# A change to a kernel

A Trainium2 kernel in Tile. Each change is traced through the code before it is run; then its result is given, and at the end why.

## The inputs

The reference program's inputs, by name, type and shape:

~~~text
L0_attn_x: float32 [32, 512, 256]
L0_attn_dn_g: float32 [256]
L0_attn_dn_b: float32 [256]
L0_attn_gates_w: float32 [256, 768]
L0_attn_gates_b: float32 [768]
L0_attn_lr_w: float32 [256, 1]
L0_attn_lr_b: float32 [1]
L0_attn_out_w: float32 [256, 256]
L0_attn_out_b: float32 [256]
L0_attn_mn_g: float32 [256]
L0_attn_mn_b: float32 [256]
L0_attn_w1: float32 [256, 256]
L0_attn_b1: float32 [256]
L0_attn_w2: float32 [256, 256]
L0_attn_b2: float32 [256]
L0_ffn_w_gate: int32 [768, 256]
L0_ffn_w_up: int32 [768, 256]
L0_ffn_w_down: int32 [256, 768]
~~~

## The kernel

This version passes the check below. Parts that the changes do not touch are left out, as marked.

~~~python
from contextlib import ExitStack
import concourse.bass as bass
import concourse.tile as tile
from concourse import mybir
from concourse.bass import ts
from concourse.masks import make_identity
from concourse._compat import with_exitstack
F32 = mybir.dt.float32
I32 = mybir.dt.int32
AF = mybir.ActivationFunctionType
ALU = mybir.AluOpType
AX = mybir.AxisListType
P = 128
B = 32
EPS = 1e-5
WSCALE = 1.0 / 127.0
# ... lines 17 to 39 left out
):
    nc = tc.nc
    N, T, C = x.shape
    HID = w_gate.shape[0]
    NT = T // P
    NF = C // P
# ... lines 46 to 54 stand in the diff
    make_identity(nc, ident)
    half = const.tile([P, NS * NT], F32)
# ... lines 57 to 70 stand in the diff
        return t
# ... lines 72 to 89 stand in the diff
            self.gen, self.rate, self.owed = gen, weight / cols, 0.0
            self.over = False
            sides.append(self)
        def run(self, cols):
            self.owed += cols * self.rate
            while self.owed > 0.0 and not self.over:
                w = next(self.gen, self)
                self.over = w is self
                self.owed -= 1.0 if w is None or self.over else w
        def finish(self):
            for _ in self.gen:
                pass
            self.over = True
            if self in sides:
                sides.remove(self)
    def spend(cols):
        for side in sides:
            side.run(cols)
# ... lines 108 to 115 left out
    GC = 3 * C + 1
# ... lines 117 to 119 left out
    lT = const.tile([P, NF, C], F32, name="lT")
    rv = const.tile([P, NF, C], F32, name="rv")
    wl = const.tile([P, C], F32, name="wl")
    obrow = const.tile([P, C], F32, name="obrow")
    sel = const.tile([1, P], F32, name="sel")
# ... lines 125 to 136 stand in the diff
            self.dng = by_feature(dn_g, "dng", nc.sync)
            self.glast = const.tile([P, 1], F32, name="glast")
            nc.sync.dma_start(self.glast, dn_g[C - 1 : C].partition_broadcast(P))
            self.put = wk.tile([P, NF, P], F32, tag="rhs", name="put", bufs=4)
            nc.gpsimd.memset(self.put, 0.0)
            nc.gpsimd.tensor_copy(self.put[:, :, LAST:P], self.dnb.unsqueeze(2))
        def load(self, lo_, hi_):
# ... lines 144 to 159 left out
        def fold(self, lo_, hi_):
            cut = slice(lo_, hi_)
            pb = ps_f.tile([P, 512], F32, tag="mm", name=f"pbias_{lo_}")
            pb = pb[:, : hi_ - lo_]
            for f in range(NF):
                nc.tensor.matmul(
                    pb, lhsT=self.put[:, f, :], rhs=self.gw[f][:, cut],
# ... lines 167 to 178 left out
            nc.vector.tensor_tensor(
                self.wt[NF - 1][:, cut], self.wt[NF - 1][:, cut], pb, ALU.add
            )
        def keys(self):
            self.fold(*CUTS[0])
# ... lines 184 to 190 stand in the diff
                    nc.tensor.transpose(
                        pt[:, ts(f, P)], self.wt[f][:, lo_ + o * P : lo_ + (o + 1) * P], ident
                    )
                nc.scalar.copy(dst[:, o, :], pt[:, :C])
            return dst
        def product(self, dst, leftT, right, name):
            pp = ps_f.tile([P, NF, C], F32, tag="mm", name=f"p{name}")
# ... lines 198 to 204 left out
        def rest(self):
# ... lines 206 to 208 left out
            kT_ = self.turned(C, "wkT")
# ... lines 210 to 216 left out
            pl = ps_f.tile([P, C], F32, tag="mm", name="pwl")
            for f in range(NF):
# ... lines 219 to 221 left out
                nc.tensor.matmul(
                    pl[:, ts(f, P)], lhsT=ones, rhs=spread_[:, f, :], start=True, stop=True
                )
            nc.scalar.copy(wl, pl)
# ... lines 226 to 255 stand in the diff
        for c in range(NT):
            nc.vector.bn_stats(st[:, c, :], src[:, c, :])
            nc.vector.bn_aggr(mv[:, c, :], st[:, c, :])
            yield
        return mv
    def rsqrt(dst, src):
        nc.gpsimd.tensor_tensor(dst, src, neghalf[:, : src.shape[1]], ALU.pow)
    class Norm:
        def __init__(self, src, tag):
            self.src, self.tag = src, tag
            self.st = small.tile(
                [P, NT, nc.vector.BN_STATS_DIM], F32, tag="bnst", name=f"bnst_{tag}"
            )
            self.mv = small.tile(
                [P, NT, nc.vector.BN_AGGR_DIM], F32, tag="bnmv", name=f"bnmv_{tag}"
            )
        def measure(self, c):
            for i in (c, c + 1):
                nc.vector.bn_stats(self.st[:, i, :], self.src[:, i, :])
            for i in (c, c + 1):
                nc.vector.bn_aggr(self.mv[:, i, :], self.st[:, i, :])
            if c + 2 == NT:
                ve = small.tile([P, NT], F32, tag="ve", name=f"ve_{self.tag}")
# ... lines 279 to 292 stand in the diff
        return m.rearrange("p (c g i) -> p g c i", g=NB, c=NT)
    def to_features(src, dst, tag):
        for f in range(NF):
            pt = ps_f.tile([P, 512], F32, tag="mm", name=f"tp_{tag}_{f}")
            for c in range(NT):
                nc.tensor.transpose(pt[:, ts(c, P)], src[:, c, ts(f, P)], ident)
            nc.scalar.copy(grouped(dst[:, f, :]), natural(pt))
        spend(T)
    class Turn:
# ... lines 302 to 309 stand in the diff
            )
            for g in range(NB):
                nc.sync.dma_start(
                    self.way[:, :, g, :].rearrange("q i t -> i q t"),
                    self.blocks[g * B : (g + 1) * B].rearrange("i q c t -> i q (c t)"),
                )
        def fetch(self, dst):
            nc.sync.dma_start(dst, self.way.rearrange("(f q) i g t -> (q i) f (g t)", f=NF))
    def spread(m):
        return m.unsqueeze(1).to_broadcast([P, NT, P])
# ... lines 320 to 329 stand in the diff
            out=vv[:, 1, :], in0=vv[:, 0, :], scalar=EPS, in1=mv[:, :, 1],
            op0=ALU.mult, op1=ALU.add,
        )
        rr = small.tile([P, 2, NT], F32, tag="rr", name=f"rr_{n}")
        rsqrt(rr.rearrange("p a t -> p (a t)"), vv.rearrange("p a t -> p (a t)"))
# ... lines 335 to 345 stand in the diff
        nc.vector.tensor_scalar(left, left, 1.0 / C, None, ALU.mult)
        both = small.tile([P, NT], F32, tag="both", name=f"both_{n}")
        nc.vector.tensor_tensor(both, rr[:, 0, :], rr[:, 1, :], ALU.mult)
        s.r2 = small.tile([P, 2, NT], F32, tag="r2", name=f"r2_{n}", bufs=5)
# ... lines 350 to 353 left out
        for c in range(NT):
            nc.vector.tensor_scalar(
                s.a[:, c, :], s.a[:, c, :], left[:, c : c + 1], rr[:, 0, c : c + 1],
                ALU.subtract, ALU.mult,
            )
# ... lines 359 to 369 stand in the diff
                yield
            t.fetch(s.ag)
        yield
    def rates(s):
        n = s.n
        s.lr = small.tile([P, NT], F32, tag="lr", name=f"lr_{n}", bufs=5)
        for c in range(NT):
            junk = wk.tile([P, C], F32, tag="junk", name=f"jl_{n}_{c}", bufs=1)
            nc.vector.tensor_tensor_reduce(
                out=junk, in0=s.a[:, c, :], in1=wl, scale=1.0, scalar=0.0,
                op0=ALU.mult, op1=ALU.add, accum_out=s.lr[:, c : c + 1],
            )
            yield
        nc.vector.tensor_tensor(s.lr, s.lr, s.r2[:, 0, :], ALU.mult)
        yield
    def to_keys(s):
        to_features(s.a, s.ag, f"a{s.n}")
# ... lines 387 to 394 stand in the diff
                pk, lhsT=wa[:, f, ts(o, P)], rhs=s.ag[:, f, :],
                start=(f == 0), stop=(f == NF - 1),
            )
        nc.scalar.copy(natural(s.kT[:, o, :]), grouped(pk))
        nc.scalar.copy(natural(s.aT[:, o, :]), grouped(s.ag[:, o, :]))
        spend(NF * 512)
    def gram(s, j):
        n = s.n
        if j == 0:
            s.gd = wk.tile([P, NT, P], F32, tag="gd", name=f"gd_{n}", bufs=2)
            s.go = {}
        w = (NT - j) * P
        pg = ps_a.tile([P, 512], F32, tag="mm", name=f"pg_{n}_{j}")
        for f in range(NF):
            nc.tensor.matmul(
                pg[:, :w], lhsT=s.kT[:, f, ts(j, P)], rhs=s.kT[:, f, j * P :],
                start=(f == 0), stop=(f == NF - 1),
            )
# ... lines 413 to 421 stand in the diff
        s.gs = s.gs.rearrange("p b a r -> p b (a r)")
# ... lines 423 to 429 stand in the diff
        for slot, s in enumerate(seqs):
            for j in range(NT):
                junk = wk.tile([P, C], F32, tag="junk", name=f"js_{s.n}_{j}", bufs=1)
                nc.vector.tensor_tensor_reduce(
                    out=junk[:, :P], in0=s.gd[:, j, :], in1=ident, scale=1.0, scalar=0.0,
# ... lines 435 to 441 left out
        yield
        for slot, s in enumerate(seqs):
            s.kn = kn[:, slot, :]
            nc.vector.tensor_tensor(s.kn, s.kn, s.r2[:, 0, :], ALU.mult)
# ... lines 446 to 459 stand in the diff
        nc.vector.tensor_scalar(ndi, di, -1.0, None, ALU.mult)
        nc.vector.tensor_tensor(
# ... lines 462 to 499 stand in the diff
        nc.vector.transpose(x[quarter[1], :, 2, :], s.yb[quarter[1]])
        s.rhs = wk.tile([P, C], F32, tag="rhs", name=f"rhs_{n}_0", bufs=4)
        nc.vector.tensor_scalar(s.rhs, s.a[:, 0, :], s.kn[:, 0:1], None, ALU.mult)
        yield
        pw = ps_a.tile([P, NT, 2, B], F32, tag="mm", name=f"pw_{n}_32")
# ... lines 505 to 513 left out
        py = ps_a.tile([P, NT, B], F32, tag="mm", name=f"py_{n}_32")
# ... lines 515 to 523 left out
        pw = ps_a.tile([P, NT, 2, B], F32, tag="mm", name=f"pw_{n}_64")
# ... lines 525 to 536 left out
        py = ps_a.tile([P, NT, 2 * B], F32, tag="mm", name=f"py_{n}_64")
# ... lines 538 to 540 left out
                start=True, stop=True,
            )
        nc.vector.tensor_copy(y[upper, :, lower], py[upper])
        yield
# ... lines 545 to 551 stand in the diff
            if i == 0:
                rhs = s.rhs
            else:
                rhs = wk.tile([P, C], F32, tag="rhs", name=f"rhs_{n}_{i}", bufs=4)
                pr = ps_a.tile([P, C], F32, tag="mm", name=f"pr_{n}_{i}")
# ... lines 557 to 561 left out
                nc.vector.scalar_tensor_tensor(
                    out=rhs, in0=s.a[:, i, :], scalar=s.kn[:, i : i + 1], in1=pr,
                    op0=ALU.mult, op1=ALU.subtract,
                )
                yield
            pu = ps_a.tile([P, C], F32, tag="mm", name=f"pu_{n}_{i}")
# ... lines 568 to 574 stand in the diff
        for o in range(NF):
            for c in range(nk):
                nc.tensor.matmul(
                    s.pp[:, o, :], lhsT=lhs[:, c, ts(o, P)], rhs=rhs[:, c, :],
# ... lines 579 to 582 left out
    def gather(s):
        yield from contract(s, s.dp, s.a, NT, "f")
        s.fT = wk.tile([P, NF, C], F32, tag="fz", name=f"fT_{s.n}", bufs=4)
        nc.scalar.copy(s.fT, s.pp)
        nc.gpsimd.tensor_copy(s.a[:, :, C - 1 : C], s.hlast)
    def through_values(s):
        yield from contract(s, s.fT, rv, NF, "z")
        s.z = wk.tile([P, NF, C], F32, tag="fz", name=f"z_{s.n}", bufs=4)
        nc.scalar.copy(s.z, s.pp)
    def through_keys(s):
        yield from contract(s, lT, s.z, NF, "m")
        s.m = wk.tile([P, NF, C], F32, tag="fz", name=f"m_{s.n}", bufs=4)
        nc.scalar.copy(s.m[:, : NF - 1, :], s.pp[:, : NF - 1, :])
        nc.vector.tensor_tensor(s.m[:, NF - 1, :], s.pp[:, NF - 1, :], obrow, ALU.add)
    class Project:
        def __init__(self, ps, acc, srcT, w, nk, tag, factor=None):
            self.ps, self.acc, self.srcT, self.w, self.nk, self.tag = ps, acc, srcT, w, nk, tag
            self.factor = factor
        def step(self, c):
            if self.factor is not None or c % 2 == 0:
                self.po = self.ps.tile([P, 2, C], F32, tag="mm", name=f"po_{self.tag}_{c}")
            for f in range(self.nk):
                src = self.srcT[f] if isinstance(self.srcT, list) else self.srcT[:, f, :]
# ... lines 606 to 618 left out
            spend(self.nk * C)
    def answer(s):
        pr = Project(ps_a, s.a, s.aT, s.m, NF, f"d{s.n}", s.r2[:, 0, :])
        s.norm = Norm(s.a, f"m{s.n}")
        for c in range(NT):
# ... lines 624 to 652 stand in the diff
                pa, lhsT=w1s[:, f, ts(o, P)], rhs=s.hT[:, f, :],
                start=(f == 0), stop=(f == NF - 1),
            )
        for c in range(0, NT, NT // 2):
            some = slice(c, c + NT // 2)
            nc.scalar.activation(
                natural(s.act[:, o, :])[:, :, some], grouped(pa)[:, :, some], AF.Relu,
                bias=b1s[:, o : o + 1], scale=1.0,
            )
        spend(NF * 512)
    def mlp_out(s, half_):
        if half_ == 0:
            s.project = Project(ps_f, s.acc, s.act, w2s, NF, f"m{s.n}")
            s.norm = Norm(s.acc, f"f{s.n}")
# ... lines 667 to 708 stand in the diff
        gens = [normalized(s) for s in seqs]
        while gens:
            for gen in list(gens):
# ... lines 712 to 720 stand in the diff
            for gen in list(gens):
                if next(gen, gens) is gens:
                    gens.remove(gen)
# ... lines 724 to 795 stand in the diff
        next(rest)
        whole(through_values(one))
        whole(rest)
        if following:
            prep.finish()
        whole(through_keys(one))
        whole(through_values(two))
# ... lines 803 to 810 stand in the diff
            keys(following[1], 0)
            normed(two, "m")
            keys(following[1], 1)
        else:
# ... lines 815 to 829 stand in the diff
        b2s = const.tile([P, C], F32, name="b2s")
        nc.scalar.dma_start(b2s, b2.partition_broadcast(P))
        for _ in normalized(first[0]):
            pass
        to_keys(first[0])
        gates.keys()
        for _ in normalized(first[1]):
            pass
        given = new_given(0)
        for i, s in enumerate(first):
            if i:
                to_keys(s)
            for o in range(NF):
# ... lines 843 to 906 stand in the diff
def kernel(**inputs):
    import numpy as _np
    import concourse.bacc as _bacc
# ... lines 910 to 914 left out
    for name in _INS:
        a = _np.ascontiguousarray(inputs[name])
        arrays[f"in_{name}_dram"] = a
        args.append(nc.dram_tensor(f"in_{name}_dram", a.shape, _mybir.dt.from_np(a.dtype), kind="ExternalInput").ap())
    for i, (shape, dtype) in enumerate(_OUTS):
        dt = _mybir.dt.from_np(_np.dtype(dtype))
        args.append(nc.dram_tensor(f"out_{i}_dram", shape, dt, kind="ExternalOutput").ap())
# ... lines 922 to 926 left out
~~~

## The check

Each version is built for the chip and then run in the instruction-level simulator with its race detector on. The run must end, and the outputs must be finite and agree with the reference within bounds. A version can fail by a data race, a semaphore race, a deadlock, NaN or inf, wrong values, a read of memory that it has not written, or a refusal by the build. The simulator fills memory that was never written with NaN and refuses most reads of bytes that still belong to an earlier tile. Tile gives a tile its slot at its first write; tiles of one tag take their slots in the order in which the code first writes them, while other ready work may be reordered; a deadlock over slots is found when the kernel is built. The race detector takes semaphore waits and drains, with what follows from them, as order. Queue order serves between TensorE's matmuls and transposes, except in the row-tile case below; on another engine it does not order a compute instruction's write after an earlier compute instruction's read, whatever the distance. It also counts as data races, when nothing orders them, two engines on one PSUM bank and 32-partition quadrant, reads included; two matmuls from different row tiles of one tiling mode into one bank and quadrant; and two Pool instructions in which different Q7 cores both read or both write the same 16 partitions, the cores being counted from each operand's start partition. A wait on an engine's compute instruction covers its earlier compute instructions. Most reads of SBUF or PSUM bytes last written under another tensor's name are refused, padding included.

## Change 1, to the kernel above

~~~diff
--- before.py
+++ after.py
@@ -46,9 +46,8 @@
     NH = HID // P
     NB = P // B
     NS = 2
-    NQ = P // (NS * NB * NT)
-    CQ = B // NQ
-    PREPARE = 20 * 1024
+    PLAIN = 12
+    PREPARE = 12 * 1024
     INVERT = 22 * 1024
     const = ctx.enter_context(tc.tile_pool(name="const", bufs=1))
     ident = const.tile([P, P], F32)
@@ -57,14 +56,6 @@
     nc.gpsimd.memset(half, 0.5)
     neghalf = const.tile([P, 2 * NT], F32)
     nc.gpsimd.memset(neghalf, -0.5)
-    own = const.tile([P, CQ, B], F32)
-    nc.gpsimd.memset(own, 0.0)
-    for q in range(NQ):
-        mine = own[q * (P // NQ) : (q + 1) * (P // NQ), :, :]
-        nc.gpsimd.affine_select(
-            out=mine, in_=mine, pattern=[[-1, CQ], [1, B]],
-            compare_op=ALU.not_equal, fill=1.0, base=-q * CQ, channel_multiplier=0,
-        )
     def zeros(shape, name):
         t = const.tile(shape, F32, name=name)
         nc.gpsimd.memset(t, 0.0)
@@ -72,18 +63,36 @@
     xparts = [zeros([P, NT, 3, B], f"xparts{i}") for i in range(NS)]
     wparts = [zeros([P, NT, 2, B], f"wparts{i}") for i in range(NS)]
     yfull = [zeros([P, NT, P], f"yfull{i}") for i in range(NS)]
-    xpool = ctx.enter_context(tc.tile_pool(name="xpool", bufs=2))
     wk = ctx.enter_context(tc.tile_pool(name="wk", bufs=2))
     small = ctx.enter_context(tc.tile_pool(name="small", bufs=4))
     dram = ctx.enter_context(tc.tile_pool(name="dram", bufs=2, space=bass.MemoryType.DRAM))
     ps_a = ctx.enter_context(tc.tile_pool(name="ps_a", bufs=4, space=bass.MemoryType.PSUM))
     ps_f = ctx.enter_context(tc.tile_pool(name="ps_f", bufs=4, space=bass.MemoryType.PSUM))
-    def load_x(n, why="first"):
-        xt = xpool.tile(
-            [P, NT, C], F32, tag=why, name=f"x_{why}_{n}", bufs=2 if why == "first" else 3
-        )
-        nc.sync.dma_start(xt, x[n].rearrange("(c p) d -> p c d", p=P))
-        return xt
+    class Columns:
+        def __init__(self, n):
+            self.nq = P // (n * NT * NB)
+            self.nc = B // self.nq
+            self.unit = const.tile([P, self.nc, B], F32, name=f"unit{n}")
+            first = small.tile([B, self.nc, B], F32, tag="unit", name=f"first{n}", bufs=2)
+            nc.gpsimd.memset(first, 0.0)
+            nc.gpsimd.affine_select(
+                out=first, in_=first, pattern=[[-1, self.nc], [1, B]],
+                compare_op=ALU.not_equal, fill=1.0, base=0, channel_multiplier=-self.nc,
+            )
+            row = dram.tile([self.nq, self.nc, B], F32, name=f"row{n}")
+            nc.gpsimd.dma_start(row, first[: self.nq])
+            nc.gpsimd.dma_start(
+                self.unit, row.unsqueeze(0).to_broadcast([P // self.nq, self.nq, self.nc, B])
+            )
+    columns = Columns(NS)
+    def load_x(n, dst):
+        nc.sync.dma_start(dst, x[n].rearrange("(c p) d -> p c d", p=P))
+    def big(name):
+        return wk.tile([P, NT, C], F32, tag="a", name=name, bufs=8)
+    def load_a(s):
+        if s.a is None:
+            s.a = big(f"a_{s.n}")
+        load_x(s.n, s.a)
     sides = []
     class Side:
         def __init__(self, gen, weight, cols):
@@ -125,12 +134,10 @@
     nc.gpsimd.memset(sel, 0.0)
     nc.gpsimd.memset(sel[:, LAST:P], 1.0)
     class Gates:
-        def __init__(self):
-            self.gw = [
-                wk.tile([P, GC], F32, tag="a", name=f"gw{f}", bufs=4) for f in range(NF)
-            ]
-            self.gb = wk.tile([1, GC], F32, tag="act", name="gb")
-            self.wlast = wk.tile([P, GC], F32, tag="act", name="wlast")
+        def __init__(self, gw):
+            self.gw = gw
+            self.gb = wk.tile([1, GC], F32, tag="feat", name="gb", bufs=4)
+            self.wlast = wk.tile([P, GC], F32, tag="feat", name="wlast", bufs=4)
             self.wt = [wk.tile([P, GC], F32, tag="dp", name=f"wt{f}") for f in range(NF)]
             self.load(*CUTS[0])
             self.dnb = by_feature(dn_b, "dnb", nc.sync)
@@ -184,7 +191,7 @@
             for f in range(NF):
                 nc.scalar.copy(wa[:, f, :], self.wt[f][:, C : 2 * C])
         def turned(self, lo_, name):
-            dst = wk.tile([P, NF, C], F32, tag="hid", name=name, bufs=NH + 1)
+            dst = wk.tile([P, NF, C], F32, tag="hid", name=name, bufs=NS * NH)
             for o in range(NF):
                 pt = ps_f.tile([P, 512], F32, tag="mm", name=f"p{name}_{o}")
                 for f in range(NF):
@@ -226,30 +233,38 @@
         def load_rest(self):
             self.load(*CUTS[1])
             self.load(*CUTS[2])
-            self.ow = wk.tile([P, NF, C], F32, tag="hid", name="ow", bufs=NH + 1)
+            self.ow = wk.tile([P, NF, C], F32, tag="hid", name="ow", bufs=NS * NH)
             nc.scalar.dma_start(self.ow, out_w.rearrange("(c p) o -> p c o", p=P))
             self.obs = wk.tile([P, C], F32, tag="rhs", name="obs", bufs=4)
             nc.scalar.dma_start(self.obs, out_b.partition_broadcast(P))
     wgT = const.tile([P, NF, HID], F32, name="wgT")
     wuT = const.tile([P, NF, HID], F32, name="wuT")
     wdT = const.tile([P, NH, C], F32, name="wdT")
-    def dequant(src, dst, name):
-        rows, cols = src.shape
-        nr, ncl = rows // P, cols // P
-        k = 1024 // cols
-        for r0 in range(0, nr, k):
-            m = min(k, nr - r0)
-            wi = wk.tile([P, m, cols], I32, tag="h", name=f"{name}_i{r0}")
-            nc.sync.dma_start(
-                wi, src[r0 * P : (r0 + m) * P].rearrange("(r p) c -> p r c", p=P)
-            )
-            wf = wk.tile([P, m, cols], F32, tag="hT", name=f"{name}_f{r0}", bufs=3)
-            nc.scalar.mul(wf, wi, WSCALE)
-            for cc in range(ncl):
-                pt = ps_f.tile([P, 512], F32, tag="mm", name=f"{name}_t{cc}_{r0}")
-                for r in range(m):
-                    nc.tensor.transpose(pt[:, ts(r, P)], wf[:, r, ts(cc, P)], ident)
-                nc.scalar.copy(dst[:, cc, r0 * P : (r0 + m) * P], pt[:, : m * P])
+    class Dequant:
+        def __init__(self, src, name, tag, bufs):
+            rows, self.cols = src.shape
+            self.name, self.parts = name, []
+            k = 1024 // self.cols
+            for r0 in range(0, rows // P, k):
+                m = min(k, rows // P - r0)
+                wi = wk.tile([P, m, self.cols], I32, tag=tag, name=f"{name}_i{r0}", bufs=bufs)
+                self.parts.append((r0, m, wi))
+            self.src = src
+        def load(self):
+            for r0, m, wi in self.parts:
+                nc.sync.dma_start(
+                    wi, self.src[r0 * P : (r0 + m) * P].rearrange("(r p) c -> p r c", p=P)
+                )
+        def turn(self, dst):
+            for r0, m, wi in self.parts:
+                wf = wk.tile([P, m, self.cols], F32, tag="ka", name=f"{self.name}_f{r0}")
+                nc.scalar.mul(wf, wi, WSCALE)
+                for cc in range(self.cols // P):
+                    pt = ps_f.tile([P, 512], F32, tag="mm", name=f"{self.name}_t{cc}_{r0}")
+                    for r in range(m):
+                        nc.tensor.transpose(pt[:, ts(r, P)], wf[:, r, ts(cc, P)], ident)
+                    nc.scalar.copy(dst[:, cc, r0 * P : (r0 + m) * P], pt[:, : m * P])
+                    yield
     def stats(src, tag):
         st = small.tile([P, NT, nc.vector.BN_STATS_DIM], F32, tag="bnst", name=f"bnst_{tag}")
         mv = small.tile([P, NT, nc.vector.BN_AGGR_DIM], F32, tag="bnmv", name=f"bnmv_{tag}")
@@ -279,14 +294,15 @@
                 nc.vector.tensor_scalar(ve, self.mv[:, :, 1], EPS, None, ALU.add)
                 self.r = small.tile([P, NT], F32, tag="r", name=f"r_{self.tag}")
                 rsqrt(self.r, ve)
-        def apply(self):
-            h = wk.tile([P, NT, C], F32, tag="h", name=f"h_{self.tag}")
-            for c in range(NT):
-                nc.vector.tensor_scalar(
-                    h[:, c, :], self.src[:, c, :], self.mv[:, c, 0:1], self.r[:, c : c + 1],
-                    ALU.subtract, ALU.mult,
-                )
-            return h
+                nm = small.tile([P, NT], F32, tag="nmn", name=f"nmn_{self.tag}")
+                nc.vector.tensor_scalar(nm, self.mv[:, :, 0], -1.0, None, ALU.mult)
+                self.mr = small.tile([P, NT], F32, tag="mr", name=f"mr_{self.tag}")
+                nc.gpsimd.tensor_tensor(self.mr, nm, self.r, ALU.mult)
+        def apply(self, c, dst):
+            nc.scalar.activation(
+                dst, self.src[:, c, :], AF.Identity,
+                bias=self.mr[:, c : c + 1], scale=self.r[:, c : c + 1],
+            )
     def grouped(m):
         return m.rearrange("p (g c i) -> p g c i", g=NB, c=NT)
     def natural(m):
@@ -302,8 +318,11 @@
         def __init__(self, tag):
             self.tag = tag
             self.blocks = wk.tile([P, NF * NB, NT, B], F32, tag="turn", name=f"turn_{tag}")
+            self.plain = self.blocks.rearrange("p q c i -> p (q c i)").rearrange(
+                "p (c d) -> p c d", c=NT
+            )
         def chunk(self, src, c):
-            nc.vector.transpose(self.blocks[:, :, c, :], src[:, c, :])
+            nc.vector.transpose(self.blocks[:, :, c, :], src)
         def send(self):
             self.way = dram.tile(
                 [NF * NB, B, NB, P], F32, tag="way", name=f"way_{self.tag}", bufs=4
@@ -320,10 +339,10 @@
     class Seq:
         def __init__(self, n):
             self.n = n
-            self.gd = None
+            self.a = None
     def normalized(s):
         n = s.n
-        mv = yield from stats(s.x, f"a{n}")
+        mv = yield from stats(s.a, f"a{n}")
         vv = small.tile([P, 2, NT], F32, tag="vv", name=f"vv_{n}")
         nc.vector.tensor_scalar(vv[:, 0, :], mv[:, :, 1], EPS, None, ALU.add)
         nc.vector.scalar_tensor_tensor(
@@ -335,11 +354,10 @@
         nm = small.tile([P, NT], F32, tag="nm", name=f"nm_{n}")
         nc.vector.tensor_scalar(nm, mv[:, :, 0], -1.0, None, ALU.mult)
         yield
-        s.a = wk.tile([P, NT, C], F32, tag="a", name=f"a_{n}", bufs=4)
         left = small.tile([P, NT], F32, tag="left", name=f"left_{n}")
         for c in range(NT):
             nc.scalar.activation(
-                s.a[:, c, :], s.x[:, c, :], AF.Identity, bias=nm[:, c : c + 1], scale=1.0,
+                s.a[:, c, :], s.a[:, c, :], AF.Identity, bias=nm[:, c : c + 1], scale=1.0,
                 accum_out=left[:, c : c + 1],
             )
             yield
@@ -359,11 +377,11 @@
             nc.gpsimd.tensor_copy(s.hlast[:, c, :], s.a[:, c, C - 1 : C])
             nc.gpsimd.tensor_copy(s.a[:, c, C - 1 : C], s.r2[:, 1, c : c + 1])
             yield
-        s.ag = wk.tile([P, NF, T], F32, tag="ag", name=f"ag_{n}")
-        if n >= NS:
+        s.ag = wk.tile([P, NF, T], F32, tag="feat", name=f"ag_{n}", bufs=4)
+        if n >= 2 * NS:
             t = Turn(f"a{n}")
             for c in range(NT):
-                t.chunk(s.a, c)
+                t.chunk(s.a[:, c, :], c)
                 yield
             t.send()
             for _ in range(4):
@@ -387,8 +405,11 @@
     def keys(s, o):
         n = s.n
         if o == 0:
-            s.kT = wk.tile([P, NF, T], F32, tag="kT", name=f"kT_{n}", bufs=2)
-            s.aT = wk.tile([P, NF, T], F32, tag="aT", name=f"aT_{n}")
+            s.kT = wk.tile([P, NF, T], F32, tag="ka", name=f"kT_{n}")
+            early = n // NS == 1
+            s.aT = wk.tile(
+                [P, NF, T], F32, tag="a" if early else "aT", name=f"aT_{n}", bufs=8 if early else 2
+            )
         pk = ps_a.tile([P, 512], F32, tag="mm", name=f"pk_{n}_{o}")
         for f in range(NF):
             nc.tensor.matmul(
@@ -413,9 +434,9 @@
         nc.scalar.copy(s.gd[:, j, :], pg[:, 0:P])
         if j < NT - 1:
             s.go[j] = wk.tile([P, w - P], F32, tag=f"go{j}", name=f"go_{n}_{j}", bufs=2)
-            nc.vector.tensor_copy(s.go[j], pg[:, P:w])
+            nc.scalar.copy(s.go[j], pg[:, P:w])
         spend(NF * w)
-    def give(s, given, slot):
+    def give(s, given):
         s.gs = wk.tile([P, NT, 2, B], F32, tag="gs", name=f"gs_{s.n}")
         second = s.gd.rearrange("p b (a h r) -> p b a h r", h=2, r=B)[:, :, :, 1, :]
         nc.scalar.copy(s.gs, second)
@@ -423,7 +444,7 @@
         for i in range(NB):
             rows = slice(i * B, (i + 1) * B)
             nc.sync.dma_start(
-                given[slot, :, i].rearrange("b r c -> r b c"), s.gd[rows, :, rows]
+                given[:, i].rearrange("b r c -> r b c"), s.gd[rows, :, rows]
             )
     def norms(g, seqs):
         ss = small.tile([P, NS, NT], F32, tag="ss", name=f"ss_{g}", bufs=2)
@@ -446,14 +467,16 @@
         yield
     def invert(g, given, seqs):
         blocks = wk.tile([P, B, B], F32, tag="blocks", name=f"blocks_{g}", bufs=1)
-        rows = P // NQ
-        for q in range(NQ):
-            nc.sync.dma_start(
-                blocks[q * rows : (q + 1) * rows], given.rearrange("s b i r c -> (s b i) r c")
-            )
+        n, nq, ncol = len(seqs), columns.nq, columns.nc
+        nc.sync.dma_start(
+            blocks,
+            given.rearrange("s b i r c -> (s b i) (r c)").unsqueeze(1).to_broadcast(
+                [n * NT * NB, nq, B * B]
+            ),
+        )
         flat = blocks.rearrange("p i j -> p (i j)")
         diag = flat[:, 0 : B * B : B + 1]
-        yield 3 * B
+        yield 14 * B
         di = small.tile([P, B], F32, tag="di", name=f"di_{g}", bufs=2)
         nc.vector.reciprocal(di, diag)
         ndi = small.tile([P, B], F32, tag="ndi", name=f"ndi_{g}", bufs=2)
@@ -462,38 +485,36 @@
             blocks, blocks, ndi.unsqueeze(2).to_broadcast([P, B, B]), ALU.mult
         )
         nc.vector.memset(diag, 1.0)
-        xc = wk.tile([P, CQ, B], F32, tag="xc", name=f"xc_{g}")
-        nc.vector.tensor_tensor(xc, own, di.unsqueeze(1).to_broadcast([P, CQ, B]), ALU.mult)
+        xc = wk.tile([P, ncol, B], F32, tag="xc", name=f"xc_{g}")
+        nc.vector.tensor_tensor(
+            xc, columns.unit, di.unsqueeze(1).to_broadcast([P, ncol, B]), ALU.mult
+        )
         yield 4 * B
         for i in range(1, B):
-            t = wk.tile([P, CQ, B], F32, tag="xt", name=f"xt_{g}_{i}")
+            t = wk.tile([P, ncol, B], F32, tag="xt", name=f"xt_{g}_{i}")
             nc.vector.tensor_tensor(
                 t[:, :, : i + 1], xc[:, :, : i + 1],
-                blocks[:, i, : i + 1].unsqueeze(1).to_broadcast([P, CQ, i + 1]), ALU.mult,
+                blocks[:, i, : i + 1].unsqueeze(1).to_broadcast([P, ncol, i + 1]), ALU.mult,
             )
             nc.vector.tensor_reduce(xc[:, :, i], t[:, :, : i + 1], axis=AX.X, op=ALU.add)
             yield B + i
-        found = dram.tile([NS, NT, NB, B, B], F32, tag="found", name=f"found_{g}")
-        for q in range(NQ):
-            nc.sync.dma_start(
-                found.rearrange("s b i c r -> (s b i) c r")[:, q * CQ : (q + 1) * CQ, :],
-                xc[q * rows : (q + 1) * rows],
-            )
-        for slot, s in enumerate(seqs):
-            s.slot = slot
+        found = dram.tile([n, NT, NB, B, B], F32, tag=f"found{n}", name=f"found_{g}")
+        nc.sync.dma_start(
+            found.rearrange("s b i (q c) r -> (s b i q) (c r)", q=nq),
+            xc.rearrange("p c r -> p (c r)"),
+        )
+        for k, s in enumerate(seqs):
             s.yb = wk.tile([P, NT, B], F32, tag="yb", name=f"yb_{s.n}")
-            nc.sync.dma_start(
-                s.yb, found[slot].rearrange("b i c r -> (i c) b r")
-            )
-        for s in seqs:
+            nc.sync.dma_start(s.yb, found[k].rearrange("b i c r -> (i c) b r"))
+        for k, s in enumerate(seqs):
             for i in range(NB):
                 mine = slice(i * B, (i + 1) * B)
                 nc.sync.dma_start(
-                    yfull[s.slot][mine, :, mine], found[s.slot, :, i].rearrange("b c r -> c b r")
+                    yfull[s.n % NS][mine, :, mine], found[k, :, i].rearrange("b c r -> c b r")
                 )
     def merge(s):
         n = s.n
-        x, w, y = xparts[s.slot], wparts[s.slot], yfull[s.slot]
+        x, w, y = xparts[s.n % NS], wparts[s.n % NS], yfull[s.n % NS]
         quarter = [slice(i * B, (i + 1) * B) for i in range(NB)]
         nc.vector.transpose(x[quarter[0], :, 0, :], s.yb[quarter[0]])
         nc.vector.transpose(x[quarter[2], :, 1, :], s.yb[quarter[2]])
@@ -545,7 +566,7 @@
     def solve(s):
         n = s.n
         yield from merge(s)
-        yi = yfull[s.slot]
+        yi = yfull[s.n % NS]
         p_ = wk.tile([P, NT - 1, C], F32, tag="p", name=f"p_{n}")
         s.dp = wk.tile([P, NT, C], F32, tag="dp", name=f"dp_{n}")
         for i in range(NT):
@@ -568,7 +589,7 @@
             nc.tensor.matmul(pu, lhsT=yi[:, i, :], rhs=rhs, start=True, stop=True)
             if i < NT - 1:
                 nc.scalar.copy(p_[:, i, :], pu)
-            nc.vector.tensor_scalar(s.dp[:, i, :], pu, s.lr[:, i : i + 1], None, ALU.mult)
+            nc.scalar.mul(s.dp[:, i, :], pu, s.lr[:, i : i + 1])
             yield
     def contract(s, lhs, rhs, nk, name):
         s.pp = ps_a.tile([P, NF, C], F32, tag="mm", name=f"p{name}_{s.n}")
@@ -624,29 +645,39 @@
             pr.step(c)
             if c % 2 == 1:
                 s.norm.measure(c - 1)
+    def by_tensor(s, stage):
+        return s.n < NS or (stage == "f" and s.n >= N - NS)
     def normed(s, stage):
-        s.h = s.norm.apply()
-        if NS <= s.n < N - NS:
-            s.turn = Turn(f"{stage}{s.n}")
+        t = Turn(f"{stage}{s.n}")
+        s.turn = t
+        if by_tensor(s, stage):
             for c in range(NT):
-                s.turn.chunk(s.h, c)
-            s.turn.send()
+                s.norm.apply(c, t.plain[:, c, :])
+            return
+        for c in range(NT):
+            h = wk.tile([P, C], F32, tag="h", name=f"h_{stage}{s.n}_{c}", bufs=3)
+            s.norm.apply(c, h)
+            t.chunk(h, c)
+        t.send()
     def turned(s, stage):
-        s.hT = wk.tile([P, NF, T], F32, tag="hT", name=f"hT_{stage}{s.n}", bufs=3)
-        if NS <= s.n < N - NS:
+        s.hT = wk.tile([P, NF, T], F32, tag="feat", name=f"hT_{stage}{s.n}", bufs=4)
+        if by_tensor(s, stage):
+            to_features(s.turn.plain, s.hT, f"{stage}{s.n}")
+        else:
             s.turn.fetch(s.hT)
-        else:
-            to_features(s.h, s.hT, f"{stage}{s.n}")
+    def fetch_residual(s):
+        s.xt = wk.tile([P, NT, C], F32, tag="x", name=f"x_{s.n}")
+        load_x(s.n, s.xt)
+        nc.gpsimd.tensor_tensor(
+            s.xt, s.xt, b2s.unsqueeze(1).to_broadcast([P, NT, C]), ALU.add
+        )
     def residual(s):
-        s.acc = s.xb
-        nc.vector.tensor_tensor(
-            s.acc, s.acc, b2s.unsqueeze(1).to_broadcast([P, NT, C]), ALU.add
-        )
-        nc.vector.tensor_tensor(s.acc, s.acc, s.a, ALU.add)
+        s.acc = s.a
+        nc.vector.tensor_tensor(s.acc, s.acc, s.xt, ALU.add)
     def mlp_in(s, o):
         n = s.n
         if o == 0:
-            s.act = wk.tile([P, NF, T], F32, tag="act", name=f"act_{n}", bufs=2)
+            s.act = wk.tile([P, NF, T], F32, tag="ka", name=f"act_{n}")
         pa = ps_f.tile([P, 512], F32, tag="mm", name=f"pa_{n}_{o}")
         for f in range(NF):
             nc.tensor.matmul(
@@ -667,42 +698,37 @@
         for c in (2 * half_, 2 * half_ + 1):
             s.project.step(c)
         s.norm.measure(2 * half_)
-    def gate(s, o):
-        if o == 0:
+    def gated(seqs):
+        for s in seqs:
             s.hid = []
-        pg = ps_f.tile([P, 512], F32, tag="mm", name=f"pgate_{s.n}_{o}")
-        for f in range(NF):
-            nc.tensor.matmul(
-                pg, lhsT=wgT[:, f, ts(o, P)], rhs=s.hT[:, f, :],
-                start=(f == 0), stop=(f == NF - 1),
-            )
-        g = wk.tile([P, T], F32, tag="hid", name=f"hid_{s.n}_{o}", bufs=NH + 1)
-        nc.scalar.activation(natural(g), grouped(pg), AF.Silu)
-        s.hid.append(g)
-        spend(NF * 512)
-    def up(s, o):
-        pu = ps_f.tile([P, 512], F32, tag="mm", name=f"pup_{s.n}_{o}")
-        for f in range(NF):
-            nc.tensor.matmul(
-                pu, lhsT=wuT[:, f, ts(o, P)], rhs=s.hT[:, f, :],
-                start=(f == 0), stop=(f == NF - 1),
-            )
-        hid = natural(s.hid[o])
-        nc.vector.tensor_tensor(hid, hid, grouped(pu), ALU.mult)
-        spend(NF * 512)
+            for o in range(NH):
+                g = wk.tile([P, T], F32, tag="hid", name=f"hid_{s.n}_{o}", bufs=NS * NH)
+                s.hid.append(g)
+                for name, w in ("gate", wgT), ("up", wuT):
+                    pp = ps_f.tile([P, 512], F32, tag="mm", name=f"p{name}_{s.n}_{o}")
+                    for f in range(NF):
+                        nc.tensor.matmul(
+                            pp, lhsT=w[:, f, ts(o, P)], rhs=s.hT[:, f, :],
+                            start=(f == 0), stop=(f == NF - 1),
+                        )
+                        spend(512)
+                        if f == NF - 1:
+                            if name == "gate":
+                                nc.scalar.activation(natural(g), grouped(pp), AF.Silu)
+                            else:
+                                nc.vector.tensor_tensor(natural(g), natural(g), grouped(pp), ALU.mult)
+                            yield
     def down(s, c):
         if c == 0:
             s.project = Project(ps_f, s.acc, s.hid, wdT, NH, f"f{s.n}")
         s.project.step(c)
         if c == NT - 1:
             nc.sync.dma_start(out[s.n].rearrange("(c p) d -> p c d", p=P), s.acc)
-    def gated_units(s):
-        for o in range(NH):
-            yield lambda o=o: gate(s, o)
-            yield lambda o=o: up(s, o)
-    def down_units(s):
-        for c in range(NT):
-            yield lambda c=c: down(s, c)
+    def downs(seqs):
+        for s in seqs:
+            for c in range(NT):
+                down(s, c)
+                yield
     n_pairs = N // NS
     pairs = [[Seq(g * NS + i) for i in range(NS)] for g in range(n_pairs)]
     def prepare(seqs):
@@ -712,9 +738,8 @@
                 if next(gen, gens) is gens:
                     gens.remove(gen)
                 yield
-        if seqs[0].n:
-            for s in seqs:
-                yield from rates(s)
+        for s in seqs:
+            yield from rates(s)
     def solution(seqs):
         gens = [solve(s) for s in seqs]
         while gens:
@@ -724,72 +749,131 @@
             yield
     def new_given(g):
         return dram.tile([NS, NT, NB, B, B], F32, tag="given", name=f"given_{g}")
-    def gram_phase(g, new, old, downs):
-        given = new_given(g)
+    def gram_phase(new, old, given):
         gram(new[0], 0)
         turned(old[1], "m")
         for j in range(1, NT):
             gram(new[0], j)
-        give(new[0], given, 0)
+        give(new[0], given[0])
         residual(old[0])
         for j in range(NT):
             gram(new[1], j)
-        give(new[1], given, 1)
-        mlp_in(old[0], 0)
-        mlp_in(old[0], 1)
+        give(new[1], given[1])
         residual(old[1])
-        mlp_out(old[0], 0)
-        mlp_out(old[0], 1)
-        return given
-    def mlp_phase(old, downs):
-        for u in downs[:1]:
-            u()
-        normed(old[0], "f")
-        for u in downs[1:2]:
-            u()
-        mlp_in(old[1], 0)
-        mlp_in(old[1], 1)
-        for u in downs[2:3]:
-            u()
-        turned(old[0], "f")
-        mlp_out(old[1], 0)
-        mlp_out(old[1], 1)
-        for u in downs[3:]:
-            u()
-    def last_mlp(old, downs):
-        turned(old[0], "m")
-        mlp_in(old[0], 0)
-        mlp_in(old[0], 1)
-        residual(old[0])
-        for u in downs[:2]:
-            u()
-        mlp_out(old[0], 0)
-        mlp_out(old[0], 1)
-        turned(old[1], "m")
-        mlp_in(old[1], 0)
-        normed(old[0], "f")
-        mlp_in(old[1], 1)
-        residual(old[1])
-        for u in downs[2:]:
-            u()
-        mlp_out(old[1], 0)
-        turned(old[0], "f")
-        mlp_out(old[1], 1)
-    def gated_phase(old, following):
-        prep = None
-        for i, u in enumerate([*gated_units(old[0]), *down_units(old[0])]):
-            if i == 2 * NH and following:
-                prep = Side(prepare(following), 2 * 31, PREPARE)
-            u()
-            if i == 1:
-                normed(old[1], "f")
-            if i == 6:
-                turned(old[1], "f")
-        return prep
+    def middle(old, older, following):
+        one, two = old
+        rest = downs(older) if older else iter(())
+        more = lambda k: [next(rest, None) for _ in range(k)]
+        mlp_in(one, 0)
+        mlp_in(one, 1)
+        more(1)
+        mlp_out(one, 0)
+        mlp_out(one, 1)
+        mlp_in(two, 0)
+        mlp_in(two, 1)
+        normed(one, "f")
+        more(1)
+        mlp_out(two, 0)
+        mlp_out(two, 1)
+        more(1)
+        turned(one, "f")
+        normed(two, "f")
+        if following:
+            for s in following:
+                load_a(s)
+        more(5)
+    def last_middle(old, older):
+        one, two = old
+        rest = downs(older)
+        more = lambda k: [next(rest, None) for _ in range(k)]
+        more(2)
+        turned(two, "m")
+        residual(one)
+        more(2)
+        residual(two)
+        mlp_in(one, 0)
+        mlp_in(one, 1)
+        more(1)
+        mlp_out(one, 0)
+        mlp_out(one, 1)
+        mlp_in(two, 0)
+        mlp_in(two, 1)
+        normed(one, "f")
+        more(1)
+        mlp_out(two, 0)
+        mlp_out(two, 1)
+        turned(one, "f")
+        normed(two, "f")
+        more(2)
+    def first_values(seqs, following, inverse, given):
+        one, two = seqs
+        gates.rest()
+        for _ in norms(0, seqs):
+            pass
+        for s in seqs:
+            for _ in rates(s):
+                pass
+        gens = [normalized(s) for s in following]
+        for _ in zip(*gens):
+            pass
+        for gen in gens:
+            for _ in gen:
+                pass
+        for _ in inverse:
+            pass
+        for s in following:
+            to_keys(s)
+            for o in range(NF):
+                keys(s, o)
+        pb = ps_f.tile([P, NF], F32, tag="mm", name="pb1")
+        for o in range(NF):
+            for f in range(NF):
+                nc.tensor.matmul(
+                    pb[:, o : o + 1], lhsT=w1s[:, f, ts(o, P)], rhs=mnb[:, f : f + 1],
+                    start=(f == 0), stop=(f == NF - 1),
+                )
+        nc.vector.tensor_tensor(b1s, b1s, pb, ALU.add)
+        for f in range(NF):
+            nc.vector.tensor_scalar(w1s[:, f, :], w1s[:, f, :], mng[:, f : f + 1], None, ALU.mult)
+        turns = [d.turn(dst) for d, dst in quantized]
+        for _ in turns[0]:
+            pass
+        turns = (None for turn in turns[1:] for _ in turn)
+        for _ in solution(seqs):
+            next(turns, None)
+        for _ in turns:
+            pass
+        for s in seqs:
+            fetch_residual(s)
+        whole = lambda gen: [None for _ in gen]
+        whole(gather(one))
+        whole(gather(two))
+        gram(following[0], 0)
+        whole(through_values(one))
+        gram(following[0], 1)
+        whole(through_values(two))
+        gram(following[0], 2)
+        whole(through_keys(one))
+        gram(following[0], 3)
+        give(following[0], given[0])
+        answer(one)
+        whole(through_keys(two))
+        normed(one, "m")
+        answer(two)
+        gram(following[1], 0)
+        turned(one, "m")
+        gram(following[1], 1)
+        normed(two, "m")
+        gram(following[1], 2)
+        gram(following[1], 3)
+        give(following[1], given[1])
+        for s in following:
+            for _ in rates(s):
+                pass
     def values_phase(seqs, following, prep):
         one, two = seqs
         for s in seqs:
-            s.xb = load_x(s.n, "again")
+            fetch_residual(s)
         whole = lambda gen: [None for _ in gen]
         whole(gather(one))
         rest = gather(two)
@@ -803,8 +887,8 @@
         answer(one)
         if following:
             keys(following[0], 0)
+            whole(through_keys(two))
             normed(one, "m")
-            whole(through_keys(two))
             keys(following[0], 1)
             answer(two)
             turned(one, "m")
@@ -815,15 +899,28 @@
             normed(one, "m")
             whole(through_keys(two))
             answer(two)
+            turned(one, "m")
             normed(two, "m")
-    with tc.manual_schedule(engines={mybir.EngineType.PE, mybir.EngineType.DVE, mybir.EngineType.SP}):
+    with tc.manual_schedule(engines={
+        mybir.EngineType.PE, mybir.EngineType.DVE, mybir.EngineType.Activation, mybir.EngineType.SP
+    }):
         first = pairs[0]
-        first[0].x = load_x(0)
-        gates = Gates()
-        first[1].x = load_x(1)
+        gw = [wk.tile([P, GC], F32, tag="a", name=f"gw{f}", bufs=8) for f in range(NF)]
+        quantized = [
+            (Dequant(w_down, "wd", "a", 8), wdT),
+            (Dequant(w_gate, "wg", "turn", 2), wgT),
+            (Dequant(w_up, "wu", "x", 2), wuT),
+        ]
+        load_a(first[0])
+        gates = Gates(gw)
+        load_a(first[1])
         gates.load_rest()
+        for s in pairs[1]:
+            load_a(s)
         w1s = matrix(w1, "w1s")
         w2s = matrix(w2, "w2s")
+        for d, _ in quantized:
+            d.load()
         b1s = by_feature(b1, "b1s", nc.scalar)
         mng = by_feature(mn_g, "mng", nc.scalar)
         mnb = by_feature(mn_b, "mnb", nc.scalar)
@@ -843,64 +940,52 @@
                 keys(s, o)
             for j in range(NT):
                 gram(s, j)
-            give(s, given, i)
-        old, downs = None, []
+            give(s, given[i])
+        inverse = invert(0, given, first)
+        next(inverse)
+        older = old = None
         for g in range(n_pairs):
             new = pairs[g]
             following = pairs[g + 1] if g + 1 < n_pairs else None
-            if old:
-                given = gram_phase(g, new, old, downs)
+            prep = None
+            if not old:
+                given = new_given(1)
+                first_values(new, following, inverse, given)
+            else:
+                if older:
+                    given = new_given(g)
+                    gram_phase(new, old, given)
+                else:
+                    turned(old[1], "m")
+                    for s in old:
+                        residual(s)
                 kn_side = Side(norms(g, new), 10, 4 * 1024)
-                inv_side = Side(invert(g, given, new), B * (4 + 3 * B // 2), INVERT - (0 if downs else HID * NT * 2))
-                mlp_phase(old, downs)
-                if following:
-                    for s in following:
-                        s.x = load_x(s.n)
-                prep = gated_phase(old, following)
-                units = gated_units(old[1])
-                downs = list(down_units(old[1]))
-            else:
-                kn_side = Side(norms(g, new), 10, 4 * 1024)
-                gates.rest()
-                pb = ps_f.tile([P, NF], F32, tag="mm", name="pb1")
-                for o in range(NF):
-                    for f in range(NF):
-                        nc.tensor.matmul(
-                            pb[:, o : o + 1], lhsT=w1s[:, f, ts(o, P)], rhs=mnb[:, f : f + 1],
-                            start=(f == 0), stop=(f == NF - 1),
-                        )
-                nc.vector.tensor_tensor(b1s, b1s, pb, ALU.add)
-                for f in range(NF):
-                    nc.vector.tensor_scalar(w1s[:, f, :], w1s[:, f, :], mng[:, f : f + 1], None, ALU.mult)
-                inv_side = Side(invert(g, given, new), B * (4 + 3 * B // 2), INVERT)
-                next(inv_side.gen)
-                dequant(w_gate, wgT, "wg")
-                dequant(w_up, wuT, "wu")
-                dequant(w_down, wdT, "wd")
-                for s in following:
-                    s.x = load_x(s.n)
+                inv_side = Side(
+                    invert(g, given, new), B * (4 + 3 * B // 2),
+                    INVERT - (0 if older else NS * NT * HID * 2),
+                )
+                middle(old, older, following)
+                work = gated(old)
+                for i in range(PLAIN):
+                    next(work)
+                    if i == 5:
+                        turned(old[1], "f")
                 inv_side.finish()
-                for s in new:
-                    for _ in rates(s):
-                        pass
-                units = iter(())
-                prep = Side(prepare(following), 2 * 31, PREPARE)
-            kn_side.finish()
-            inv_side.finish()
-            for _ in solution(new):
-                u = next(units, None)
-                if u:
-                    u()
-                elif not old:
-                    spend(1024)
-            for u in units:
-                u()
-            values_phase(new, following, prep)
-            old = new
-        last_mlp(old, downs)
-        gated_phase(old, None)
-        for u in [*gated_units(old[1]), *down_units(old[1])]:
-            u()
+                kn_side.finish()
+                for i, _ in enumerate(solution(new)):
+                    next(work, None)
+                    if i == 3 and following:
+                        prep = Side(prepare(following), 2 * 31, PREPARE)
+                for _ in work:
+                    pass
+                values_phase(new, following, prep)
+            older, old = old, new
+        last_middle(old, older)
+        for i, _ in enumerate(gated(old)):
+            if i == 5:
+                turned(old[1], "f")
+        for _ in downs(old):
+            pass
 _PARTS = ['x', 'dn_g', 'dn_b', 'gates_w', 'gates_b', 'lr_w', 'lr_b', 'out_w', 'out_b', 'mn_g', 'mn_b', 'w1', 'b1', 'w2', 'b2']
 _INS = ['L0_attn_' + p for p in _PARTS] + ['L0_ffn_w_gate', 'L0_ffn_w_up', 'L0_ffn_w_down']
 _OUTS = [((32, 512, 256), 'float32')]
~~~

### Trace

1. Diff in order.
   - Constants: `own`, `NQ` and `CQ` go. `Columns` adds `unit2` (const), `first2` (small), `row2` (DRAM).
   - `xpool` goes. `big` and `load_a` use wk tag "a" with 8 bufs.
   - `Gates`: `gw` stays in "a"; `gb` and `wlast` move to "feat" (4). `turned` and `ow` use "hid" with NS*NH.
   - `Dequant` splits load from turn: sources in "a", "turn", "x"; `wf` in "ka", no bufs given.
   - `Norm.apply` moves to ScalarE with `mr`, chunk by chunk; `Turn` gains `plain`.
   - `normalized` works in place in `s.a`; `ag` and `hT` go to "feat". `kT` and `act` go to "ka"; `aT` uses "a" or "aT".
   - `gram`'s `go` copy and `solve`'s `dp` move to ScalarE. `give` takes its slice `given[i]` and `invert` gets new layouts.
   - `residual` accumulates into `s.a`, with `fetch_residual` in "x". Phases are rewritten, `first_values` is new, and Activation joins `manual_schedule`.

2. `Columns` with n=2: nq = 128/(2*4*4) = 4, nc = 8. Does `unit` match the new partition order? The fill lands where -8p - c + r = 0, so row q has its ones at r = 8q+c for q = 0..3. The broadcast view [32, 4, 8, 32] gives partition 4k+q row q. `blocks` is loaded as [32, 4, 1024], so partition 4k+q holds block k. `found` is stored as `(s b i q) (c r)`, column 8q+c. All three agree. Source and destination of two of these DMAs have different ranks with equal counts (128*1024 and 128*256); no printed line shows a rank check.

3. `give(s, given[i])`: `given[0]` is [NT, NB, B, B], so `given[:, i]` is [4, 32, 32]. After "b r c -> r b c" it matches `s.gd[rows, :, rows]`, [32, 4, 32]. Fits.

4. `Norm.apply`: r*x + mr with mr = -mean*r equals the old (x - mean)*r. `mr` is made on Pool from SBUF operands starting at partition 0, so each core stays on its own 16 partitions. `self.r` and `nm` are written before the read. The moved `go` copy and `dp` scaling read PSUM from ScalarE, which the Trainium skill's PSUM page permits.

5. Tag "a", 8 slots, in first-write order: `a_0`, `gw0`, `gw1`, `a_1`, `a_2`, `a_3`, `wd_i`, a total of 7. `aT_2` takes the eighth. Does `aT_3` find one? `gates.rest()` stands at the head of `first_values`, ahead of `keys`, and it contains the printed remaining gate work, so the `gw` slots free. In `middle` at g=1, `a_4` and `a_5` join `a_0..a_3`, `aT_2`, `aT_3`: 8. At g=2, `a_6` and `a_7` take the slots of `aT_2` and `aT_3`, last read in `answer` at g=1. Later, `a_8` and `a_9` replace `a_0` and `a_1`, whose stores come from `downs` one phase earlier. This tag holds.

6. Tag "feat", 4 slots: `gb`, `wlast`, `ag_0`, `ag_1`, then `ag_2` after the first pair's `keys`, which read `ag_0` and `ag_1` last. In a middle round, `hT_f` of the old pair plus the `ag` of the following pair make 4, and the `hT_f` tiles are done when `for _ in work` ends, before `hT_m` of the new pair. No cycle there.

7. Tag "turn", 2 slots: `wg_i`, then `turn_m0`, `turn_m1`. `turns` is exhausted before `normed(one, "m")`. Each `f` tile takes a slot whose `m` tile was already sent or transposed. For the last pair's f stage, `by_tensor` reads `plain`, a view of the same `blocks` tile, so no other tensor's name is involved.

8. Tag "ka": `kT = wk.tile(..., tag="ka", name=f"kT_{n}")`, `wf = wk.tile(..., tag="ka", ...)` and `act` likewise, all without bufs. The pool line is `tc.tile_pool(name="wk", bufs=2)`, so there are 2 slots. Can a third tile be wanted while two are live?
   - First pair: `keys` and `gram` of sequence 0 run together, then those of sequence 1. `kT_0` and `kT_1` are finished by the last `gram(s, j)` of that loop.
   - In `first_values`, `for s in following: to_keys(s)` followed by `keys(s, o)` writes `kT_2` and then `kT_3` through `nc.scalar.copy(natural(s.kT[:, o, :]), grouped(pk))`. Both slots are now held.
   - The readers of `kT_2` are the matmuls in `gram(following[0], j)`. The first stands after `whole(gather(two))`, the last (j=3) after `whole(through_keys(one))`. For `kT_3`, they are `gram(following[1], 0..3)`, later still.
   - Between them: `turns = [d.turn(dst) for d, dst in quantized]` and `for _ in turns[0]: pass`. The first trip, for `w_down`, issues `nc.scalar.mul(wf, wi, WSCALE)`, the first write of a third "ka" tile.

9. Could a slot free before that multiply by another route? `kT_2` can be released only after its gram matmuls. Those are on PE, and `manual_schedule` names PE and Activation, fixing both in code order. On PE, `nc.tensor.transpose(pt[:, ts(r, P)], wf[:, r, ts(cc, P)], ident)` precedes every `gram(following[...])`, and it needs `wf`. So `wf` waits for gram's matmuls, gram waits behind the transposes in PE order, and the transposes wait for `wf`. Is the order of first writes in doubt? One tag's tiles are first written in code order, and ACT's copies into `kT_2` and `kT_3` precede the multiply on the same fixed engine. The cycle closes with no freedom left. In the version before the change, `kT` had its own tag with 2 bufs and `wf` used "hT" with 3, so these never shared slots.

10. Does the same tag hold in later rounds? At g≥2, `gram_phase` ends both grams before `mlp_in` writes `act`; at g=1, the grams stand at the end of `first_values`. Only the dequantization point collides.

11. Space: "ka" and "feat" replace `kT`, `ag`, `act` and the `hT` slots; `xpool` (5 slots of 4 KiB) goes while "a" gains 4 slots and "x" has 2. The total cannot be formed.

12. Ranking: the "ka" cycle is certain on every permitted schedule and is met while Tile assigns slots during the build, ahead of any simulated value or race. The DMA rank difference is only a possibility with no printed line against it. The forecast is a slot deadlock: `wf` of `w_down` waiting on `kT_2` or `kT_3`.

Verdict before the run: it deadlocks (chance of passing: 4 in 100).

### Result

The version deadlocked.

~~~text
DeadlockException: Deadlock detected!
Tile wd_f0_743 (needed by I-744, InstActivation from kernel.py::261) is waiting for a slot of tag 'ka' of pool 'wk' (bufs=2); all of that tag's slots are held by kT_2_699, kT_3_723.
Tile x_0_963 (needed by I-964, InstDMACopy from kernel.py::89) is waiting for a slot of tag 'x' of pool 'wk' (bufs=2); all of that tag's slots are held by wu_i0_121, wu_i4_122.
If the tiles on a line above must be live at the same time, raise bufs= for their tag or give some of them another tag.
  line 1007, in kernel: with _tile.TileContext(nc) as tc:
~~~

## Trying a fix

Steps 8 and 9 found it: `wd_f0_743` is the third "ka" tile, held out by `kT_2_699` and `kT_3_723`. `x_0_963` merely waits for `wu_i0_121` and `wu_i4_122`, whose turns come later. `wf` needs equal-sized slots idle then: "feat", after `keys` has read `ag_2` and `ag_3`.

~~~diff
--- before.py
+++ after.py
@@ -258,5 +258,7 @@
         def turn(self, dst):
             for r0, m, wi in self.parts:
-                wf = wk.tile([P, m, self.cols], F32, tag="ka", name=f"{self.name}_f{r0}")
+                wf = wk.tile(
+                    [P, m, self.cols], F32, tag="feat", name=f"{self.name}_f{r0}", bufs=4
+                )
                 nc.scalar.mul(wf, wi, WSCALE)
                 for cc in range(self.cols // P):
~~~

Every "feat" tile before `wf` has its readers ahead of the transposes, provided the left-out part of `gates.rest()` finishes with `gb` and `wlast`, as is likely. The first `hT` comes after all turns, and "ka" then holds only `kT` and `act`. A `wf` has at most 1024 elements per partition, so no slot grows. The rewritten phases and the reshaped DMAs remain untested; a fault hidden there is the main risk. Chance of passing: 77 in 100.

The patched version passed the check.

The run bears out that with `wf` in "feat" the slot deadlock goes and no fault behind it fails the check; it does not prove the guess that `gates.rest()` finishes with `gb` and `wlast`, and the patch was not run on a chip. In the cause, "the third "ka" tile" is loose to the point of false: `kT_0` to `kT_3` come first, so `wd_f0` is the fifth, and the third wanted at once. The patch cures the fault and keeps the change. It gives up separate slots: the first `hT` tiles now follow the `wf` tiles in "feat", while no `wf` waits for an `hT`, since every turn comes before the first `hT`. Moving the `keys` calls of `first_values` behind all the turns would also remove this cycle by the printed order, but it was not run.

## Why change 1 failed

A tile takes its slot at its first write, and tiles of one tag are first written in code order. That rule comes from the check's text. Once all slots of a tag are held, a later tile therefore gets one only if all accessors of an earlier tile, writes as well as reads, can run without it. Before the change, `kT` had 2 slots of its own and `wf` took its slots from "hT", so no `kT` could hold `wf` out.

On a chip. The build stops while the instructions are being ordered, so no program exists and nothing reaches a chip.

On a chip. The build stops while the instructions are being ordered, so no program exists and nothing reaches a chip.

The trace in hindsight. The forecast was right, by the real cause: steps 8 and 9 decided it.

Step 5 is false in "`wd_i`, a total of 7" and "`aT_2` takes the eighth". The names `wu_i0` and `wu_i4` put HID between 5 and 8 blocks of 128, so for `w_down` `k = 1024 // self.cols` is 1 and its 2 row blocks make 2 tiles. The total is 8, and `aT_2` and `aT_3` need freed slots, likely those of `gw0` and `gw1`. Step 7's "`wg_i`, then" is likewise two tiles, `wg_i0` and `wg_i4`, which fill both "turn" slots.

Step 5's release of the `gw` slots rested partly on left-out lines of `gates.rest()`. Step 2's "two of these DMAs have different ranks" is false: `blocks` is [128, 32, 32] and its source [32, 4, 1024], both of rank 3 and different only in shape. Only the load of `unit`, rank 3 from rank 4, has different ranks. The doubt of steps 2 and 12 is settled in any case: the patched version keeps those DMAs and passed.

To carry over. When a change puts more tiles into one tag, takes slots from it or moves its first writes and reads, list which tiles of that tag are live at each first write. Where all slots are held, check whether the reader that frees one waits for the new tile, through data or through the fixed order of an engine.
